# Layer-1 weight loading in the edge pass: merged DMAs, a respaced layout for the attention vectors, and a new schedule slot for the load

A Trainium2 kernel in raw Bass, reviewed for correctness before it was run.

## The reference

~~~python
import numpy as np
import jax
import jax.numpy as jnp
def _softmax(x, axis=-1):
    return jax.nn.softmax(x, axis=axis)
def _gelu(x):
    return jax.nn.gelu(x, approximate=True)
def _silu(x):
    return jax.nn.silu(x)
def _sigmoid(x):
    return jax.nn.sigmoid(x)
def _layernorm(x, axis=-1, eps=1e-05):
    m = jnp.mean(x, axis=axis, keepdims=True)
    v = jnp.var(x, axis=axis, keepdims=True)
    return (x - m) / jnp.sqrt(v + eps)
def _scatter_add(tgt, idx, src, axis=0):
    return tgt.at[idx].add(src)
def _segment_sum(src, seg, n):
    return jax.ops.segment_sum(src, seg, n)
kernel_name = 'mk_adj_resnorm_d2_adj_r2_a765ba'
def setup_inputs(seed: int=0):
    np.random.seed(seed)
    _w = jnp.asarray
    def _rec_inputs():
        import jax
        import jax.numpy as jnp
        _gk = jax.random.key(seed)
        x = -0.0005207 + 1.001 * jax.random.normal(jax.random.fold_in(_gk, 1), (2048, 256), jnp.float32)
        _w = (1.0 + jnp.arange(2048, dtype=jnp.float32)) ** (-0.5)
        _w = _w / _w.mean()
        _pij = jnp.clip(0.00195312 * _w[:, None] * _w[None, :], 0.0, 1.0)
        _a = jax.random.uniform(jax.random.fold_in(_gk, 2), (2048, 2048)) < _pij
        adj = _a.astype(jnp.int32)
        return (x, adj)
    x, adj = _rec_inputs()
    def _L0_gnn_setup():
        import jax, jax.numpy as jnp
        import numpy as np
        HEAD_SIZE = 8
        QK_DIM = 256
        V_DIM = 256
        N = 2048
        ATT_DIM = QK_DIM // HEAD_SIZE
        SCALE = ATT_DIM ** (-0.5)
        NEG_FILL = jnp.float32(-9000000000000000.0)
        key = jax.random.key(seed)
        k1, k2, k3, k4 = jax.random.split(key, 4)
        x1 = jax.random.normal(k1, (N, QK_DIM), dtype=jnp.float32)
        x2 = jax.random.normal(k2, (N, QK_DIM), dtype=jnp.float32)
        v = jax.random.normal(k3, (N, V_DIM), dtype=jnp.float32)
        adj = jax.random.randint(k4, (N, N), 0, 2, dtype=jnp.int32)
        return {'x1': x1, 'x2': x2, 'v': v, 'adj': adj}
    _L0_gnn_all = _L0_gnn_setup()
    _L0_gnn_in = {k: v for k, v in _L0_gnn_all.items() if k in ('x2', 'v')}
    del _L0_gnn_all
    def _L1_gnn_setup():
        import jax, jax.numpy as jnp
        import numpy as np
        B, IN_F, OUT_F, H = (1024, 256, 256, 8)
        D = OUT_F // H
        key = jax.random.key(seed)
        ks = jax.random.split(key, 4)
        x = jax.random.normal(ks[0], (B, IN_F), dtype=jnp.float32)
        W_w = jax.random.normal(ks[1], (OUT_F, IN_F), dtype=jnp.float32) * (1.0 / np.sqrt(IN_F))
        W_b = jnp.zeros((OUT_F,), dtype=jnp.float32)
        a = jax.random.normal(ks[2], (2 * D, 1), dtype=jnp.float32) * 0.1
        adj = jax.random.randint(ks[3], (B, B), 0, 2, dtype=jnp.int32)
        return {'x': x, 'adj': adj, 'W_w': W_w, 'W_b': W_b, 'a': a}
    _L1_gnn_all = _L1_gnn_setup()
    _L1_gnn_in = {k: v for k, v in _L1_gnn_all.items() if k in ('W_w', 'W_b', 'a')}
    del _L1_gnn_all
    return {'x': x, 'adj': adj, 'L0_gnn_x2': _L0_gnn_in['x2'], 'L0_gnn_v': _L0_gnn_in['v'], 'L1_gnn_W_w': _L1_gnn_in['W_w'], 'L1_gnn_W_b': _L1_gnn_in['W_b'], 'L1_gnn_a': _L1_gnn_in['a']}
def reference(x, adj, L0_gnn_x2, L0_gnn_v, L1_gnn_W_w, L1_gnn_W_b, L1_gnn_a):
    import jax
    import jax.numpy as jnp
    def _L0_gnn_ref(x1, x2, v, adj):
        import jax, jax.numpy as jnp
        import numpy as np
        HEAD_SIZE = 8
        QK_DIM = 256
        V_DIM = 256
        N = 2048
        ATT_DIM = QK_DIM // HEAD_SIZE
        SCALE = ATT_DIM ** (-0.5)
        NEG_FILL = jnp.float32(-9000000000000000.0)
        n = x1.shape[0]
        q = x1.reshape(n, HEAD_SIZE, -1).transpose(1, 0, 2) * SCALE
        k = x2.reshape(n, HEAD_SIZE, -1).transpose(1, 0, 2)
        vv = v.reshape(n, HEAD_SIZE, -1).transpose(1, 0, 2)
        scores = jnp.einsum('hnd,hmd->hnm', q, k)
        scores = jnp.where(adj > 0, scores, NEG_FILL)
        attn = jax.nn.softmax(scores, axis=-1)
        out = jnp.einsum('hnm,hmd->hnd', attn, vv)
        return out.transpose(1, 0, 2).reshape(n, -1)
    def _L1_gnn_ref(x, adj, W_w, W_b, a):
        import jax, jax.numpy as jnp
        import numpy as np
        B, IN_F, OUT_F, H = (1024, 256, 256, 8)
        D = OUT_F // H
        Bn = x.shape[0]
        h = (x @ W_w.T + W_b).reshape(Bn, H, D)
        a_src, a_dst = (a[:D, 0], a[D:, 0])
        s_src = jnp.einsum('bhd,d->bh', h, a_src)
        s_dst = jnp.einsum('bhd,d->bh', h, a_dst)
        e = jax.nn.leaky_relu(s_src[:, None, :] + s_dst[None, :, :], negative_slope=0.2)
        e = jnp.where(adj[:, :, None] == 0, jnp.float32(-1000000000.0), e)
        attn = jax.nn.softmax(e, axis=1)
        h_prime = jnp.einsum('ijh,jhd->ihd', attn, h).reshape(Bn, H * D)
        return jax.nn.elu(h_prime)
    x = _layernorm(x + _L0_gnn_ref(x, L0_gnn_x2, L0_gnn_v, adj), axis=-1)
    x = _layernorm(x + _L1_gnn_ref(x, adj, L1_gnn_W_w, L1_gnn_W_b, L1_gnn_a), axis=-1)
    return x
_drawn_inputs = setup_inputs
def setup_inputs(seed=0):
    import zlib
    import numpy as np
    out = dict(_drawn_inputs(seed))
    spreads = {'L1_gnn_W_b': (0.0, 0.1)}
    factors = {}
    for name, (base, spread) in spreads.items():
        noise = np.random.default_rng([zlib.crc32(name.encode()), seed]).standard_normal(out[name].shape)
        drawn = base * np.exp(spread * noise) if base else spread * noise
        out[name] = jnp.asarray(drawn.astype(out[name].dtype))
    for name, factor in factors.items():
        out[name] = (out[name] * factor).astype(out[name].dtype)
    return out
~~~

## The kernel before

This version passed the check below.

Parts that the change does not touch are left out, as marked.

~~~python
from contextlib import ExitStack
import concourse.bass as bass
from concourse import mybir
F32 = mybir.dt.float32
BF16 = mybir.dt.bfloat16
I32 = mybir.dt.int32
I16 = mybir.dt.int16
ALU = mybir.AluOpType
ACT = mybir.ActivationFunctionType
AX_X = mybir.AxisListType.X
ts = bass.ts
P = 128
H = 8
SLOPE = 0.2
EPS = 1e-5
NEG0 = 9000000000000000.0
NEG1 = 1000000000.0
STEPS = (1 + 3 * H + 5, 1 + 5 * H + 8)
ELU_AT = 1 + 5 * H + 1
BIG = 2.0 ** 100
TINY = 1e-30
TOP = 8
RUN = 16
RING = (24, 44)
TURNED = 24
WEIGHTED = (3, 10)
PLACES_AHEAD = 64
CHUNKS = (16, 8, 6, 5, 5, 4, 4, 4, 4, 4, 3, 3, 3, 3, 3, 3)
SEGS = (16,) + (8,) * 2 + (4,) * 7 + (2,) * 6
BIG_TILE = 0
GROUPS = ((1,), (0,), (10, 11, 12, 13), (6, 7, 8, 9), (4, 5), (2, 3), (14, 15))
KEEP = (24, 0, 16, 16, 24, 24, 16)
BIG_GROUP = 1
REACH = (32, 128, 32, 32, 32, 32, 32)
RUN_ON = 10
LAND_ON = 4
TURN_ON = 7
AHEAD = 1.5
FORESIGHT = 0.1
V_FIRST = 15
LATER = {"rows": 20.0, ("weigh", 0): 20.0, ("sums", 0): 2.0, ("fill", 0): 2.0, "flags": -20.0, "evac": 5.0, ("diagonal", 0): 5.0,
# ... lines 42 to 135 left out
class Order:
    def __init__(self):
        self.stages, self.last = {}, {}
    def put(self, engine, time, rank, stage, *after, lag=0.08, holds=None, frees=None):
        after = {a for a in after if a}
        rank += LATER.get(stage[:2], LATER.get(stage[0], 0.0))
# ... lines 142 to 195 left out
def all_stages(plan):
    NG, NK, NQ = len(GROUPS), len(plan.order), plan.n_chunks
# ... lines 198 to 219 left out
    def list_stages(g):
        n, k0, rank = len(GROUPS[g]), plan.k0[g], g - AHEAD
        for k in range(k0, k0 + n):
            big = plan.order[k] == BIG_TILE
            put("SP", 0.5, rank, ("load", k), ("sign", k - 2) if k >= 2 else None, lag=5.0)
            put("ACT", 2.5, rank - 0.2, ("sign", k), ("load", k), last_rows(k - 2) if k >= 2 else None)
            for p in range(parts_of[k]):
                time = (3.0 if big else 0.66 if parts_of[k] == 4 else 1.25) + (2.5 if big else (0.8 if KEEP[g] == 16 else 1.2) if p == parts_of[k] - 1 else 0.0)
                kept_free = g and not big and p == parts_of[k] - 1
                put("DVE", time, rank, ("rows", k, p, parts_of[k]), ("sign", k), ("pack", g - 1) if kept_free else None, ("check", g - 1 - (g - 1 == BIG_GROUP)) if kept_free else None)
        put("ACT", 0.4, rank - 0.2, ("count", g), ("sign", k0 + n - 1))
        put("POOL", 0.25, rank, ("filled", g), ("sign", k0 + n - 1))
# ... lines 232 to 250 left out
    def gather_stages(layer, g):
        for q in range(plan.q0[g], plan.q0[g] + plan.C[g]):
# ... lines 253 to 255 left out
            else:
                after += [("store", NK - 1), ("weigh",) + where[len(where) // 2 - 1], ("back", 1, plan.behind(q) - 1) if plan.behind(q) else None,
                          ("turn", 1, plan.behind(q, TURN_ON) - 1) if plan.behind(q, TURN_ON) else None]
            put("POOL", 1.25, 100 * layer + g, ("gather", layer, q), *after, lag=2.0 if layer else 3.1)
    def edge_stages(layer, g):
        n, rank = layer * NG + g, 100 * layer + g
# ... lines 262 to 299 left out
    def tile_stages(layer, k, rank):
        end = last_sums(layer, k)
        if layer == 0:
# ... lines 303 to 310 left out
            put("ACT", 0.45, rank - 0.3, ("evac", k), ("project", k), ("store", k - 2) if k >= 2 else None)
            put("SP", 0.5, rank - 2, ("store", k), ("evac", k), lag=2.2)
            g = plan.group_of_k(k)
            if k == plan.k0[g] + len(GROUPS[g]) - 1:
                put("POOL", 0.7, rank - 0.3, ("spread", g), ("evac", k))
        else:
            put("DVE", 0.7, rank - 0.2, ("norm_a", k), end, ("emit", k - 4) if k >= 4 else ("normed", NK - 4 + k))
            put("ACT", 0.9, rank - 0.3, ("elu", k), ("norm_a", k), ("norm_b", k - 2) if k >= 2 else None)
            put("DVE", 0.95, rank - 0.2, ("norm_b", k), ("elu", k))
            put("ACT", 1.0, rank - 0.3, ("spread_of_b", k), ("norm_b", k))
            if k % 2:
                put("ACT", 0.5, rank - 0.3, ("guess", k // 2), ("spread_of_b", k))
                put("DVE", 0.8, rank - 0.3, ("refine", k // 2), ("guess", k // 2))
            put("ACT", 0.6, rank - 0.3, ("emit", k), ("refine", k // 2), ("out", k - 2) if k >= 2 else None)
            put("SP", 0.5, rank - 2, ("out", k), ("emit", k), lag=2.2)
    put("SP", 0.0, 0.0, ("v",), lag=18.0)
    put("SP", 9.5, 0.5, ("w",), ("load", 4), lag=4.0)
    put("PE", 2.2, 0.0, ("sum_w",), ("w",), ("copy_mean", 0))
    put("ACT", 0.7, 0.0, ("copy_w",), ("sum_w",))
    put("POOL", 5.8, 0.0, ("split_b",), ("copy_w",))
    for g in range(NG):
        put("SP", 0.5 if g > 1 else 0.0, g - 1.0 if g > 1 else 0.0, ("x", g), ("load", max(plan.k0[g] + len(GROUPS[g]) - 1, 5)) if g > 1 else None, lag=5.0 if g > 1 else (10.0, 12.0)[g])
    for j in range(4):
        put("PE", 2.5 if j < 3 else 1.6, 0.0, ("mean_v", j), ("v",))
    put("ACT", 0.45, 0.0, ("copy_mean", 0), ("mean_v", 3))
    for g in range(NG):
        list_stages(g)
        gather_stages(0, g)
        edge_stages(0, g)
    for k in range(NK):
        tile_stages(0, k, plan.group_of_k(k))
    for g in range(NG):
# ... lines 343 to 365 left out
def general_pass(nc, block, x, xT, adj, kT, v, wT, w_b, a, out, sdT_dram, needed, out_stored, seen):
    N, C = x.shape
    D = C // H
    NT = N // P
    NB = N // 512
    SCALE = float(D) ** -0.5
    with ExitStack() as ctx:
        def sb(name, shape, dt=F32):
            return ctx.enter_context(nc.sbuf_tensor(name, shape, dt))
        def psum(name, shape):
            return ctx.enter_context(nc.psum_tensor(name, shape, F32))
        def sem(name):
            return ctx.enter_context(nc.semaphore(name))
# ... lines 379 to 415 left out
        S = [{n: sem(f"{n}{layer}") for n in names} for layer in range(2)]
# ... lines 417 to 427 left out
        def _(sp):
            for stored in out_stored:
                sp.wait_ge(stored, 16 * (NT // 2))
            with sp.If(seen["sp"] > 0):
# ... lines 432 to 434 left out
                sp.dma_start(wT_sb[:], wT.rearrange("(k p) c -> p k c", p=P)).then_inc(loaded, 16)
                sp.dma_start(bias_row[:], w_b.rearrange("(a c) -> a c", a=1)).then_inc(loaded, 16)
                sp.dma_start(a_b[:], a.rearrange("k b -> b k").to_broadcast([P, 2 * D])).then_inc(loaded, 16)
                sp.wait_ge(sd_copied, NT)
                sp.wait_ge(norm_ready, 1)
                sp.dma_start(sdT_dram, sdT[:]).then_inc(sd_stored, 16)
                sp.wait_ge(sd_stored, 16)
                sp.dma_start(big[:], sdT_dram.rearrange("(a h) n -> a h n", a=1).to_broadcast([P, H, N])).then_inc(layer1_loaded, 16)
                sp.wait_ge(norm_ready, 2)
                sp.dma_start(out.rearrange("(t p) c -> p t c", p=P), res[:]).then_inc(out_done, 16)
# ... lines 445 to 466 left out
        def _(pe):
            with pe.If(pe.value_load(needed, min_val=0, max_val=1) > 0):
# ... lines 469 to 472 left out
                for layer in range(2):
# ... lines 474 to 476 left out
                    if layer == 1:
                        pe.wait_ge(norm_ready, 1)
                        for t in range(NT):
# ... lines 480 to 487 left out
                            for k in range(2):
                                nc.tensor.matmul(ps_m[:, 0:C], xt_sb[:, k, :], wT_sb[:, k, :], start=(k == 0), stop=False)
                            nc.tensor.matmul(ps_m[:, 0:C], ones_row[:], bias_row[:], start=False, stop=True).then_inc(h_ready, 1)
                        for t in range(NT):
                            pe.wait_ge(hstep, 4 * (t + 1))
# ... lines 493 to 560 left out
        def _(dve):
            with dve.If(seen["dve"] > 0):
# ... lines 563 to 565 left out
                for layer in range(2):
# ... lines 567 to 569 left out
                    if layer == 1:
                        hs = Steps(dve, hstep)
                        for t in range(NT):
                            dve.wait_ge(h_copied, t + 1)
                            for k, dst in ((0, ssrc), (1, sdst)):
                                hs.wait()
                                hs.did(nc.vector.tensor_tensor(att[:].rearrange("p (h d) -> p h d", d=D), val[:, t, :].rearrange("p (h d) -> p h d", d=D),
                                                               a_b[:, k * D:(k + 1) * D].unsqueeze(1).to_broadcast([P, H, D]), ALU.mult))
                                hs.wait()
                                hs.did(nc.vector.tensor_reduce(dst[:, t, :], att[:].rearrange("p (h d) -> p h d", d=D), AX_X, ALU.add))
                    with dve.Fori(0, NT) as t:
# ... lines 581 to 586 left out
                        for h in range(H):
# ... lines 588 to 600 left out
                            st.wait()
                            nc.vector.tensor_reduce(nmax[:], score[:], AX_X, ALU.max, negate=True).then_inc(s["max_ready"], 1)
                            dve.wait_ge(s["probs_ready"], n + 2)
                            st.did(nc.vector.reciprocal(rinv[:], rsum[:]))
# ... lines 605 to 640 left out
def edge_pass(nc, block, x, adj, kv, w_nat, wT, w_b, a, out, table, needed, out_stored):
    seen = {}
    N, C = x.shape
    D = C // H
    NT = N // P
    D1 = D + 1
    CV = H * D1
    CG = CV + H
    CX = CG + H
    SCALE = float(D) ** -0.5
    plan = Plan()
    NG = len(GROUPS)
    MAXG = max(len(g) for g in GROUPS)
    MAXK = max(KEEP)
    M0 = TOP * SEGS[BIG_TILE] * 2
    with ExitStack() as ctx:
        def sb(name, shape, dt=F32):
            return ctx.enter_context(nc.sbuf_tensor(name, shape, dt))
        def psum(name, shape):
            return ctx.enter_context(nc.psum_tensor(name, shape, F32))
        def sem(name):
            return ctx.enter_context(nc.semaphore(name))
        ident = sb("e_ident", [P, P])
        identb = sb("e_identb", [P, P], BF16)
        row_no = sb("e_row_no", [P, P])
        mean_w = sb("e_mean_w", [P, P])
        below = sb("e_below", [P, P])
        edge_at = sb("e_edge_at", [P, 16])
        place_no = sb("e_place_no", [P, MAXK])
        tile_base = sb("e_tile_base", [P, NT])
        caps = sb("e_caps", [P, NT])
        part_no = sb("e_part_no", [P, 1])
        first_rows = sb("e_first_rows", [P, 1], I32)
        a_diag = sb("e_a_diag", [P, 2, 2 * H])
        w_sb = sb("e_w_sb", [P, 2, C])
        w_flat = w_sb[0:3].rearrange("p k c -> p (k c)")
        b_less = w_flat[:, 0:CX]
        b_parts = w_flat[:, CX:CX + CX // 2].bitcast(BF16)
        onesb = w_flat[:, CX + CX // 2:CX + CX // 2 + P // 2].bitcast(BF16)
        less = w_flat[:, 2 * C - 2:2 * C]
        w_ext = sb("e_w_ext", [P, 2, CX])
        b_row = sb("e_b_row", [3, CX])
        b_col = sb("e_b_col", [P, 2])
        xres = sb("e_xres", [P, NT, C])
        left = sb("e_left", [P, 2, 2, MAXG, C])
        diagonal = sb("e_diagonal", [P, 3, P])
        mean_row = sb("e_mean_row", [P, CV])
        x_sums = sb("e_x_sums", [P, 2, NT])
        x_sum = sb("e_x_sum", [P, 2])
# ... lines 690 to 735 left out
        pens = sb("e_pens", [P, plan.pens_width], BF16)
        ring = sb("e_ring", [P, RING[0], C + CV])
        ring_flat = ring[:].rearrange("p r c -> p (r c)")
        rings = [ring, ring_flat[:, 0:RING[1] * CG].rearrange("p (r c) -> p r c", c=CG)]
        v_all = ring_flat[:, RING[0] * (C + CV) - NT * CV:]
        prod = sb("e_prod", [P, 2, 2 * C])
        score = sb("e_score", [P, 2, 18, H])
# ... lines 743 to 745 left out
        weight_t = sb("e_weight_t", [P, P])
        weighted_0 = sb("e_weighted", [P, WEIGHTED[0], 2 * CV])
        left_flat = left[:].rearrange("p a b k c -> p (a b k c)")
        weighted = [weighted_0[:, i, :] for i in range(WEIGHTED[0])] + [left_flat[:, C + i * 2 * CV:C + (i + 1) * 2 * CV] for i in range(WEIGHTED[1] - WEIGHTED[0])]
        rden = sb("e_rden", [P, H])
        y = sb("e_y", [P, 4, C])
# ... lines 752 to 775 left out
        S = {}
# ... lines 777 to 837 left out
        def _(sp):
# ... lines 839 to 844 left out
                n, k0, _, _ = lens(g)
                t0 = GROUPS[g][0]
                sp.dma_start(xres[:, k0:k0 + n, :], x[t0 * P:(t0 + n) * P, :].rearrange("(t p) c -> p t c", p=P)).then_inc(x_loaded[g], 16)
            load_adj(0)
            load_adj(1)
            load_x(1)
            sp.dma_start(v_all.rearrange("p (t c) -> p t c", c=CV), kv[:, C:C + CV].rearrange("(t p) c -> p t c", p=P)).then_inc(s("v_loaded"), 16)
            load_adj(2)
            load_adj(3)
            for stage in stages:
                if stage[0] == "load" and stage[1] >= 4:
                    load_adj(stage[1])
                elif stage[0] == "w":
                    sp.wait_ge(s("cleared"), 4)
                    sp.dma_start(w_sb[:], w_nat.rearrange("(k p) c -> p k c", p=P)).then_inc(s("w_loaded"), 16)
                    for o in range(2):
                        sp.dma_start(b_col[:, o:o + 1], w_b[o * P:(o + 1) * P].rearrange("(p a) -> p a", a=1)).then_inc(s("w_loaded"), 16)
                    for k in range(2):
                        sp.dma_start(w_ext[:, k, 0:CV].rearrange("p (h e) -> p h e", e=D1)[:, :, 0:D], wT[k * P:(k + 1) * P, :].rearrange("p (h d) -> p h d", d=D)).then_inc(s("w_loaded"), 16)
                    for p in range(3):
                        sp.dma_start(b_row[p:p + 1, 0:CV].rearrange("p (h e) -> p h e", e=D1)[:, :, 0:D], w_b.rearrange("(a h d) -> a h d", a=1, d=D)).then_inc(s("w_loaded"), 16)
                    for h in range(H):
                        rows = slice(h % 4 * D, h % 4 * D + D)
                        sp.dma_start(a_diag[rows, h // 4, h:h + 1], a[D:2 * D, :]).then_inc(s("w_loaded"), 16)
                        sp.dma_start(a_diag[rows, h // 4, H + h:H + h + 1], a[0:D, :]).then_inc(s("w_loaded"), 16)
                elif stage[0] == "x" and stage[1] >= 2:
                    load_x(stage[1])
                elif stage[0] == "store":
                    k = stage[1]
                    t = plan.order[k]
                    sp.wait_ge(s("row_ready"), k + 1)
                    sp.dma_start(table[t * P:(t + 1) * P, :], hx[:, k % 2, :]).then_inc(table_stored[k % 2], 16)
                elif stage[0] == "out":
                    k = stage[1]
                    t = plan.order[k]
                    if k == NT - 1:
                        seen["sp"] = sp.value_load(needed, min_val=0, max_val=1)
                    sp.wait_ge(s("emitted"), k + 1)
                    sp.dma_start(out[t * P:(t + 1) * P, :], y_out[:, k % 2, :]).then_inc(out_stored[k % 2], 16)
        @block.gpsimd
        def _(pool):
            own = Steps(pool, s("pool_step"))
            nc.gpsimd.iota(val_codes[:, 0, :], pattern=[[1, N]], base=1, channel_multiplier=0, allow_small_or_imprecise_dtypes=True).then_inc(s("const_ready"), 1)
            own.did(nc.gpsimd.iota(first_rows[:], pattern=[[0, 1]], base=P * plan.order[0], channel_multiplier=1))
            own.did(nc.gpsimd.memset(ident[:], 0.0))
# ... lines 890 to 893 left out
            nc.gpsimd.affine_select(out=ident[:], in_=ident[:], compare_op=ALU.not_equal, fill=1.0, base=0,
                                    pattern=[[-1, P]], channel_multiplier=1).then_inc(s("const_ready"), 1)
            nc.gpsimd.iota(edge_at[:], pattern=[[P, 16]], base=0, channel_multiplier=1, allow_small_or_imprecise_dtypes=True).then_inc(s("const_ready"), 1)
            nc.gpsimd.iota(place_no[:], pattern=[[1, MAXK]], base=0, channel_multiplier=0, allow_small_or_imprecise_dtypes=True).then_inc(s("const_ready"), 1)
            nc.gpsimd.iota(row_no[:], pattern=[[1, P]], base=1, channel_multiplier=0, allow_small_or_imprecise_dtypes=True).then_inc(s("const_ready"), 1)
            nc.gpsimd.iota(sign_row[:, :, 1], pattern=[[0, NT]], base=1, channel_multiplier=1, allow_small_or_imprecise_dtypes=True).then_inc(s("const_ready"), 1)
            nc.gpsimd.iota(part_no[:], pattern=[[0, 1]], base=0, channel_multiplier=1, allow_small_or_imprecise_dtypes=True).then_inc(s("const_ready"), 1)
            for k, t in enumerate(plan.order):
                nc.gpsimd.memset(tile_base[:, k:k + 1], float(P * plan.c_first[t])).then_inc(s("const_ready"), 1)
            nc.gpsimd.indirect_dma_start(out=xres[:, 0, :], out_offset=None, in_=x, in_offset=bass.IndirectOffsetOnAxis(ap=first_rows[:], axis=0)).then_inc(x_loaded[0], 16)
            pool.wait_ge(s("const_ready"), 3)
            nc.gpsimd.tensor_copy(identb[:], ident[:]).then_inc(s("const_ready"), 1)
            nc.gpsimd.memset(kth[:], 0.0).then_inc(s("const_ready"), 1)
            nc.gpsimd.memset(mean_w[:], 1.0 / N).then_inc(s("const_ready"), 1)
            own.did(nc.gpsimd.memset(flags[:], 0.0))
            nc.gpsimd.memset(a_diag[:], 0.0).then_inc(s("cleared"), 1)
            nc.gpsimd.memset(w_ext[:, :, 0:CV], 0.0).then_inc(s("cleared"), 1)
            nc.gpsimd.memset(b_row[:, 0:CV], 0.0).then_inc(s("cleared"), 1)
            pool.wait_ge(s("cleared"), 3)
            nc.gpsimd.memset(b_row[:, 0:CV].rearrange("p (h e) -> p h e", e=D1)[:, :, D:D1], 1.0).then_inc(s("cleared"), 1)
            nc.gpsimd.memset(eps[:], EPS).then_inc(s("const_ready"), 1)
            nc.gpsimd.memset(minus_half[:], -0.5).then_inc(s("const_ready"), 1)
            for k, t in enumerate(plan.order):
                nc.gpsimd.memset(caps[:, k:k + 1], float(P * CHUNKS[t]) + 0.75).then_inc(s("const_ready"), 1)
            for stage in stages:
                if stage[0] == "gather":
                    _, layer, q = stage
                    if q >= RING[layer]:
                        pool.wait_ge(s("weighted_ready"), plan.batch_of[layer, q - RING[layer]] + 1)
                    if layer == 0:
                        pool.wait_ge(s("found"), plan.found_by(q))
# ... lines 925 to 950 left out
                elif stage[0] == "shift":
                    k = stage[1]
                    one = slice(k % 4, k % 4 + 1)
                    pool.wait_ge(s("var_ready"), k + 1)
                    at_least(pool, "normed", k - 3)
# ... lines 956 to 963 left out
                elif stage[0] == "split_b":
# ... lines 965 to 968 left out
                    for j in range(2):
                        own.did(nc.gpsimd.tensor_copy(b_parts, b_row[:]))
                        own.wait()
                        own.did(nc.gpsimd.tensor_scalar(b_less, b_parts, less[:, j:j + 1], None, ALU.mult))
                        own.wait()
                        own.did(nc.gpsimd.tensor_tensor(b_row[:], b_row[:], b_less, ALU.add))
                        own.wait()
                    nc.gpsimd.tensor_copy(b_parts, b_row[:]).then_inc(s("bias_split"), 1)
                elif stage[0] == "filled":
                    g = stage[1]
# ... lines 979 to 981 left out
                elif stage[0] == "flags":
# ... lines 983 to 988 left out
                    own.wait()
                    rels = rel[:, g % 2, 0:C_g].unsqueeze(2).to_broadcast([P, C_g, H])
                    ends = rel_end[:, g % 2, 0:C_g].unsqueeze(2).to_broadcast([P, C_g, H])
                    to = [flags[:, g % 2, i, H:(C_g + 1) * H].rearrange("p (c h) -> p c h", h=H) for i in range(2)]
                    own.did(nc.gpsimd.tensor_scalar(to[0], rels, 0.0, -BIG, ALU.is_equal, ALU.mult))
# ... lines 994 to 1018 left out
        def _(act):
            own = Steps(act, s("act_step"))
            nc.scalar.preload_act_table_set("natural_log_exp_and_others")
            for stage in stages:
# ... lines 1023 to 1034 left out
                elif stage[0] == "check":
                    g = stage[1]
                    n, k0, _, _ = lens(g)
                    K = KEEP[g]
# ... lines 1039 to 1060 left out
                elif stage[0] == "copy_pens":
                    g, i = stage[1:3]
                    CH = plan.C[g] * H
# ... lines 1064 to 1073 left out
                elif stage[0] == "copy_w":
                    act.wait_ge(s("w_summed"), 1)
                    for k in range(2):
                        nc.scalar.copy(w_ext[:, k, CV:CX], pj[:, k * 2 * H:(k + 1) * 2 * H]).then_inc(s("w_ready"), 1)
                    nc.scalar.copy(b_row[:, CV:CX], pj[0:3, 4 * H:6 * H]).then_inc(s("w_ready"), 1)
                elif stage[0] == "copy_mean":
                    act.wait_ge(s("mean_summed"), stage[1] + 1)
                    at_least(act, "sums_read", stage[1] * NT)
                    nc.scalar.activation(mean_row[:], pj[:, 0:CV], ACT.Copy, scale=(1.0, 1.0 / N)[stage[1]]).then_inc(s("mean_ready"), 1)
                elif stage[0] == "exp":
                    _, layer, g = stage
                    n = layer * NG + g
                    CH = plan.C[g] * H
# ... lines 1087 to 1136 left out
                elif stage[0] == "guess":
                    j = stage[1]
                    two = slice(j % 2 * 2, j % 2 * 2 + 2)
                    act.wait_ge(s("const_ready"), N_CONST)
                    own.did(nc.scalar.activation(log_var[:, two], squares[:, two], ACT.Ln, bias=eps[:], scale=1.0 / C))
# ... lines 1142 to 1152 left out
        def _(pe):
            for stage in stages:
                if stage[0] == "prefix":
# ... lines 1156 to 1160 left out
                    if g == BIG_GROUP + 1:
                        pe.wait_ge(s("slots_copied"), CHUNKS[BIG_TILE])
                    nc.tensor.matmul(pl[:, 0:n], below[:], signs[:, k0:k0 + n], start=True, stop=True).then_inc(s("off_summed"), 1)
                elif stage[0] == "move":
                    g = stage[1]
                    n, k0, q0, C_g = lens(g)
                    W = width(g)
# ... lines 1168 to 1170 left out
                    for c in range(C_g):
                        i = plan.tile_in_group(g, c)
                        to = pl[:, c * W:(c + 1) * W]
                        nc.tensor.matmul(to, sel(q0 + c), slot_hi[:, g % 2, i * W:(i + 1) * W], start=True, stop=False)
                        last = nc.tensor.matmul(to, sel(q0 + c), slot_lo[:, g % 2, i * W:(i + 1) * W], start=False, stop=True)
                    last.then_inc(s("list_moved"), 1)
                elif stage[0] == "move_big":
# ... lines 1178 to 1185 left out
                    bank = place_banks[c % 2]
                    nc.tensor.matmul(bank[:, 0:M0], sel(q), rank0[:], start=True, stop=True)
                    nc.tensor.matmul(bank[:, M0:2 * M0], sel(q), hi0[:], start=True, stop=False)
                    nc.tensor.matmul(bank[:, M0:2 * M0], sel(q), lo0[:], start=False, stop=True).then_inc(s("slots_moved"), 1)
                elif stage[0] == "turn_pens":
                    g, i = stage[1:3]
                    CH, X = plan.C[g] * H, REACH[g]
# ... lines 1193 to 1196 left out
                    for which in plan.pen_turns[g][i]:
                        some = flags[:, g % 2, which, :]
                        if which == 0:
                            nc.tensor.matmul(pt[0:CH, at:at + X], some[:, 0:CH], identb[:, P - X:P], start=True, stop=True)
                            at += X
                        nc.tensor.matmul(pt[0:CH, at:at + P], some[:, H:H + CH], identb[:], start=True, stop=True)
                        last = nc.tensor.matmul(pt[0:CH, at + P:at + P + X], some[:, 2 * H:2 * H + CH], identb[:, 0:X], start=True, stop=True)
                        at += P + X
                    last.then_inc(s("edges_turned"), 1)
                elif stage[0] == "turn_edges":
                    _, q, m = stage
                    pe.wait_ge(s("const_ready"), N_CONST)
                    turn_bank_free(pe, stage)
                    for j in range(m):
                        last = nc.tensor.matmul(pt[:, j * P:(j + 1) * P], sel(q + j), identb[:], start=True, stop=True)
                    last.then_inc(s("edges_turned"), 1)
                elif stage[0] == "sum_w":
                    pe.wait_ge(s("mean_ready"), 1)
                    pe.wait_ge(s("w_loaded"), 16 * (8 + 2 * H))
                    for k in range(2):
                        for o in range(2):
                            nc.tensor.matmul(pj[:, k * 2 * H:(k + 1) * 2 * H], w_sb[:, o, k * P:(k + 1) * P], a_diag[:, o, :], start=(o == 0), stop=(o == 1))
                    for o in range(2):
                        last = nc.tensor.matmul(pj[0:3, 4 * H:6 * H], b_col[:, o:o + 1].to_broadcast([P, 3]), a_diag[:, o, :], start=(o == 0), stop=(o == 1))
                    last.then_inc(s("w_summed"), 1)
                elif stage[0] == "mean_v":
                    j = stage[1]
                    if j == 0:
                        pe.wait_ge(s("const_ready"), N_CONST)
                        pe.wait_ge(s("v_loaded"), 16)
                    for t in range(j * NT // 4, (j + 1) * NT // 4):
                        last = nc.tensor.matmul(pj[:, 0:CV], mean_w[:], v_all[:, t * CV:(t + 1) * CV], start=(t == 0), stop=(t == NT - 1))
                    if j == 3:
                        last.then_inc(s("mean_summed"), 1)
                elif stage[0] == "mean_h":
                    pe.wait_ge(s("h_ready"), NT)
                    pe.wait_ge(s("columns_summed"), 1)
                    nc.tensor.matmul(pj[:, 0:CV], manyb, b_parts[:, 0:CV], start=True, stop=False)
                    for j in range(2):
                        last = nc.tensor.matmul(pj[:, 0:CV], x_sum[:, j:j + 1].to_broadcast([P, P]), w_ext[:, j, 0:CV], start=False, stop=(j == 1))
                    last.then_inc(s("mean_summed"), 1)
                elif stage[0] == "queries":
# ... lines 1239 to 1251 left out
                elif stage[0] == "turn_src":
# ... lines 1253 to 1256 left out
                    for c in range(C_g):
                        k = k0 + plan.tile_in_group(g, c)
                        last = nc.tensor.matmul(pt[:, c * 3 * H:(c + 1) * 3 * H], sel(q0 + c), upper(src_parts[:, :, k, :]), start=True, stop=True)
                    last.then_inc(s("src_turned"), 1)
                elif stage[0] == "turn":
                    _, layer, g = stage
                    n = layer * NG + g
                    CH = plan.C[g] * H
# ... lines 1265 to 1271 left out
                elif stage[0] == "back":
                    _, layer, g = stage
                    n = layer * NG + g
                    CH = plan.C[g] * H
                    pe.wait_ge(s("exp_ready"), n + 1)
                    nc.tensor.transpose(softmax[bank_of(n)][:, 0:CH], weight_t[0:CH, :], ident[0:CH, 0:CH]).then_inc(s("weight_turned"), 1)
                elif stage[0] == "fill":
# ... lines 1279 to 1282 left out
                    at_least(pe, "sums_read", n - 1)
                    nc.tensor.matmul(po[n % 2][:, 0:CV], diagonal[:, n % 3, :], mean_row[:], start=True, stop=False)
                elif stage[0] == "sums":
                    _, layer, g, i = stage
# ... lines 1287 to 1289 left out
                    for j in range(m):
# ... lines 1291 to 1300 left out
                        else:
                            pe.wait_ge(s("chosen"), q + 1)
                        last = nc.tensor.matmul(po[n % 2][:, 0:CV], selection(layer, q, 1)[:, 0, :], weighted[plan.weighed_into(b)][:, j * CV:(j + 1) * CV], start=False, stop=final)
                    if plan.reports[b]:
                        last.then_inc(s("sums_done"), 1)
# ... lines 1306 to 1328 left out
                elif stage[0] == "bad_sum":
                    pe.wait_ge(s("bad_ready"), 1)
                    pe.wait_ge(s("mean_ready"), 2)
                    nc.tensor.matmul(pj[:, 0:5 * NT], mean_w[:], bad[:].rearrange("p a t -> p (a t)"), start=True, stop=True).then_inc(s("bad_summed"), 1)
        @block.vector
        def _(dve):
# ... lines 1335 to 1339 left out
            def divide(n, k):
# ... lines 1341 to 1344 left out
                st.wait()
                v.tensor_tensor(by_head(y[:, k % 4, :]), sums[:, :, 0:D], rden[:].unsqueeze(2).to_broadcast([P, H, D]), ALU.mult).then_inc(s("sums_read"), 1)
                dve.wait_ge(s("sums_read"), n + 1)
            st.did(v.memset(score[:], 0.0))
            dve.wait_ge(s("const_ready"), 1)
            st.did(v.tensor_copy(val_codes[:, 1, :], val_codes[:, 0, :]))
            for stage in stages:
# ... lines 1352 to 1416 left out
                elif stage[0] == "place":
                    g = stage[1]
                    n, k0, _, _ = lens(g)
                    K, W = width(g) - 3, width(g)
# ... lines 1421 to 1435 left out
                elif stage[0] == "pack":
                    g = stage[1]
                    n, k0, _, _ = lens(g)
                    K, W = width(g) - 3, width(g)
# ... lines 1440 to 1450 left out
                elif stage[0] == "find":
# ... lines 1452 to 1464 left out
                    else:
                        K, W = KEEP[g], width(g)
# ... lines 1467 to 1491 left out
                elif stage[0] == "score":
# ... lines 1493 to 1520 left out
                    else:
# ... lines 1522 to 1525 left out
                        while c < C_g:
                            at = (q0 + c) % RING[1]
                            m = min(C_g - c, RING[1] - at)
                            st.did(v.tensor_tensor(score[:, n % 2, 1 + c:1 + c + m, :], src[:, q0 + c:q0 + c + m, :], rings[1][:, at:at + m, CV:CG], ALU.add))
                            c += m
                        st.wait()
                        sc = score[:, n % 2, 1:1 + C_g, :]
                        v.scalar_tensor_tensor(out=sc, in0=sc, scalar=SLOPE, in1=sc, op0=ALU.mult, op1=ALU.max).then_inc(s("scores_ready"), 1)
                elif stage[0] == "scan":
                    _, layer, g = stage
                    n = layer * NG + g
                    CH, X = plan.C[g] * H, REACH[g]
# ... lines 1538 to 1567 left out
                elif stage[0] == "weigh":
# ... lines 1569 to 1577 left out
                    if had is not None:
                        dve.wait_ge(s("sums_done"), plan.reports_by(had))
                    v.tensor_tensor(weighted[plan.weighed_into(b)][:, 0:m * CV].rearrange("p (c h d) -> p c h d", c=m, d=D1), rings[layer][:, at:at + m, lo:lo + CV].rearrange("p c (h d) -> p c h d", d=D1),
                                    softmax[bank_of(n)][:, c0 * H:(c0 + m) * H].rearrange("p (c h) -> p c h", h=H).unsqueeze(3).to_broadcast([P, m, H, D1]), ALU.mult).then_inc(s("weighted_ready"), 1)
                elif stage[0] == "norm":
                    k = stage[1]
# ... lines 1584 to 1587 left out
                elif stage[0] == "normed" and ends_layer(stage[1]):
                    k = stage[1]
                    one = slice(k % 4, k % 4 + 1)
                    dve.wait_ge(s("normed"), k)
                    dve.wait_ge(s("shift_ready"), k + 1)
# ... lines 1593 to 1605 left out
                elif stage[0] == "refine":
                    j = stage[1]
                    two = slice(j % 2 * 2, j % 2 * 2 + 2)
                    if j == NT // 2 - 1:
                        seen["dve"] = dve.value_load(needed, min_val=0, max_val=1)
# ... lines 1611 to 1618 left out
                    dve.wait_ge(s("refined"), j + 1)
                elif stage[0] == "column_sums":
                    dve.wait_ge(s("turns_copied"), turns_before["turn_norm", NT - 1] + 1)
                    dve.wait_ge(s("slots_moved"), CHUNKS[BIG_TILE])
                    st.did(v.memset(manyb, float(N)))
                    v.tensor_reduce(x_sum[:], x_sums[:], AX_X, ALU.add).then_inc(s("columns_summed"), 1)
                    st.wait()
                elif stage[0] == "needed":
                    dve.wait_ge(s("bad_summed"), 1)
                    st.did(v.tensor_reduce(bad_sum[:], pj[0:1, 0:5 * NT], AX_X, ALU.add))
                    st.wait()
                    st.did(v.tensor_scalar(needed, bad_sum[:], 0.0, None, ALU.is_gt))
                    st.wait()
    return seen
N_BELOW = 2
N_LIST = 26
N_CONST = 45
def resnorm_gnn(nc, x, xT, adj, kv, kT, v, w_nat, wT, w_b, a, out, table, sdT_dram):
    with nc.sbuf_tensor("needed", [1, 1], I32) as needed:
        with nc.semaphore("out_stored_even") as even, nc.semaphore("out_stored_odd") as odd:
            with nc.Block() as block:
                seen = edge_pass(nc, block, x, adj, kv, w_nat, wT, w_b, a, out, table, needed[:], [even, odd])
                general_pass(nc, block, x, xT, adj, kT, v, wT, w_b, a, out, sdT_dram, needed[:], [even, odd], seen)
def kernel(x, adj, L0_gnn_x2, L0_gnn_v, L1_gnn_W_w, L1_gnn_W_b, L1_gnn_a):
    import numpy as np
    import concourse.bacc as bacc
    from concourse.bass_utils import run_bass_kernel_spmd
    nc = bacc.Bacc("TRN2", target_bir_lowering=False, num_devices=1)
    x, x2, v, w = (np.asarray(t) for t in (x, L0_gnn_x2, L0_gnn_v, L1_gnn_W_w))
    by_head = v.reshape(v.shape[0], H, -1)
    kv = np.concatenate([x2, np.concatenate([by_head, np.ones_like(by_head[:, :, :1])], axis=2).reshape(v.shape[0], -1)], axis=1)
    laid_out = {
        "x": x, "xT": x.T, "adj": adj, "kv": kv, "kT": x2.T, "v": v,
        "w_nat": w, "wT": w.T, "w_b": L1_gnn_W_b, "a": L1_gnn_a,
    }
    arrays, args = {}, []
    for name, arr in laid_out.items():
        arr = np.ascontiguousarray(arr)
        arrays[f"in_{name}"] = arr
        args.append(nc.dram_tensor(f"in_{name}", arr.shape, mybir.dt.from_np(arr.dtype), kind="ExternalInput").ap())
    N, C = x.shape
    args.append(nc.dram_tensor("out_0", x.shape, F32, kind="ExternalOutput").ap())
    args.append(nc.dram_tensor("table", (N, C + 2 * H), F32, kind="Internal").ap())
    args.append(nc.dram_tensor("sdT_dram", (H, N), F32, kind="Internal").ap())
# ... lines 1663 to 1665 left out
~~~

## The change

The change cuts the DMAs that bring in the second layer's weights, bias and attention vectors from 24 to 13, so that the SP queue spends less time issuing them. The block-diagonal matrix of attention vectors gets a second view with a row step of 20, in which heads `i` and `4 + i` share a column, so one broadcast DMA fills both. The bias column and the three bias rows each become one DMA. The load also loses its tie to the fifth adjacency tile, and its cost and latency in the schedule model are set again.

~~~diff
--- before.py
+++ after.py
@@ -323,9 +323,9 @@
                 put("DVE", 0.8, rank - 0.3, ("refine", k // 2), ("guess", k // 2))
             put("ACT", 0.6, rank - 0.3, ("emit", k), ("refine", k // 2), ("out", k - 2) if k >= 2 else None)
             put("SP", 0.5, rank - 2, ("out", k), ("emit", k), lag=2.2)
     put("SP", 0.0, 0.0, ("v",), lag=18.0)
-    put("SP", 9.5, 0.5, ("w",), ("load", 4), lag=4.0)
+    put("SP", 6.0, 0.5, ("w",), lag=14.0)
     put("PE", 2.2, 0.0, ("sum_w",), ("w",), ("copy_mean", 0))
     put("ACT", 0.7, 0.0, ("copy_w",), ("sum_w",))
     put("POOL", 5.8, 0.0, ("split_b",), ("copy_w",))
     for g in range(NG):
@@ -670,9 +670,11 @@
         tile_base = sb("e_tile_base", [P, NT])
         caps = sb("e_caps", [P, NT])
         part_no = sb("e_part_no", [P, 1])
         first_rows = sb("e_first_rows", [P, 1], I32)
-        a_diag = sb("e_a_diag", [P, 2, 2 * H])
+        a_spread = sb("e_a_diag", [P, 2 * DIAG_STEP])
+        a_diag = a_spread[:, 0:4 * H].rearrange("p (o c) -> p o c", o=2)
+        a_places = a_spread[:].rearrange("p (o x) -> p o x", x=DIAG_STEP)
         w_sb = sb("e_w_sb", [P, 2, C])
         w_flat = w_sb[0:3].rearrange("p k c -> p (k c)")
         b_less = w_flat[:, 0:CX]
         b_parts = w_flat[:, CX:CX + CX // 2].bitcast(BF16)
@@ -856,18 +858,15 @@
                     load_adj(stage[1])
                 elif stage[0] == "w":
                     sp.wait_ge(s("cleared"), 4)
                     sp.dma_start(w_sb[:], w_nat.rearrange("(k p) c -> p k c", p=P)).then_inc(s("w_loaded"), 16)
-                    for o in range(2):
-                        sp.dma_start(b_col[:, o:o + 1], w_b[o * P:(o + 1) * P].rearrange("(p a) -> p a", a=1)).then_inc(s("w_loaded"), 16)
+                    sp.dma_start(b_col[:].unsqueeze(2), w_b.rearrange("(o p a) -> p o a", p=P, a=1), allow_slow_non_contiguous=True).then_inc(s("w_loaded"), 16)
                     for k in range(2):
                         sp.dma_start(w_ext[:, k, 0:CV].rearrange("p (h e) -> p h e", e=D1)[:, :, 0:D], wT[k * P:(k + 1) * P, :].rearrange("p (h d) -> p h d", d=D)).then_inc(s("w_loaded"), 16)
-                    for p in range(3):
-                        sp.dma_start(b_row[p:p + 1, 0:CV].rearrange("p (h e) -> p h e", e=D1)[:, :, 0:D], w_b.rearrange("(a h d) -> a h d", a=1, d=D)).then_inc(s("w_loaded"), 16)
-                    for h in range(H):
-                        rows = slice(h % 4 * D, h % 4 * D + D)
-                        sp.dma_start(a_diag[rows, h // 4, h:h + 1], a[D:2 * D, :]).then_inc(s("w_loaded"), 16)
-                        sp.dma_start(a_diag[rows, h // 4, H + h:H + h + 1], a[0:D, :]).then_inc(s("w_loaded"), 16)
+                    sp.dma_start(b_row[:, 0:CV].rearrange("p (h e) -> p h e", e=D1)[:, :, 0:D], w_b.rearrange("(a h d) -> a h d", a=1, d=D).to_broadcast([3, H, D])).then_inc(s("w_loaded"), 16)
+                    for i in range(4):
+                        for j in range(2):
+                            sp.dma_start(a_places[i * D:(i + 1) * D, :, j * H + i:j * H + i + 1], a[(1 - j) * D:(2 - j) * D, :].unsqueeze(1).to_broadcast([D, 2, 1]), allow_slow_non_contiguous=True).then_inc(s("w_loaded"), 16)
                 elif stage[0] == "x" and stage[1] >= 2:
                     load_x(stage[1])
                 elif stage[0] == "store":
                     k = stage[1]
@@ -905,9 +904,9 @@
             nc.gpsimd.tensor_copy(identb[:], ident[:]).then_inc(s("const_ready"), 1)
             nc.gpsimd.memset(kth[:], 0.0).then_inc(s("const_ready"), 1)
             nc.gpsimd.memset(mean_w[:], 1.0 / N).then_inc(s("const_ready"), 1)
             own.did(nc.gpsimd.memset(flags[:], 0.0))
-            nc.gpsimd.memset(a_diag[:], 0.0).then_inc(s("cleared"), 1)
+            nc.gpsimd.memset(a_spread[:], 0.0).then_inc(s("cleared"), 1)
             nc.gpsimd.memset(w_ext[:, :, 0:CV], 0.0).then_inc(s("cleared"), 1)
             nc.gpsimd.memset(b_row[:, 0:CV], 0.0).then_inc(s("cleared"), 1)
             pool.wait_ge(s("cleared"), 3)
             nc.gpsimd.memset(b_row[:, 0:CV].rearrange("p (h e) -> p h e", e=D1)[:, :, D:D1], 1.0).then_inc(s("cleared"), 1)
@@ -1211,9 +1210,9 @@
                         last = nc.tensor.matmul(pt[:, j * P:(j + 1) * P], sel(q + j), identb[:], start=True, stop=True)
                     last.then_inc(s("edges_turned"), 1)
                 elif stage[0] == "sum_w":
                     pe.wait_ge(s("mean_ready"), 1)
-                    pe.wait_ge(s("w_loaded"), 16 * (8 + 2 * H))
+                    pe.wait_ge(s("w_loaded"), 16 * N_W)
                     for k in range(2):
                         for o in range(2):
                             nc.tensor.matmul(pj[:, k * 2 * H:(k + 1) * 2 * H], w_sb[:, o, k * P:(k + 1) * P], a_diag[:, o, :], start=(o == 0), stop=(o == 1))
                     for o in range(2):
@@ -1630,8 +1629,10 @@
                     st.did(v.tensor_scalar(needed, bad_sum[:], 0.0, None, ALU.is_gt))
                     st.wait()
     return seen
 N_BELOW = 2
+N_W = 13
+DIAG_STEP = 20
 N_LIST = 26
 N_CONST = 45
 def resnorm_gnn(nc, x, xT, adj, kv, kT, v, w_nat, wT, w_b, a, out, table, sdT_dram):
     with nc.sbuf_tensor("needed", [1, 1], I32) as needed:
~~~

## The check

The check is the build for the chip, then a run in the instruction-level simulator with its race detector on. The run must end, and the outputs must be finite and agree with the reference within bounds. The ways it can end:

A. it passes
B. a data race: two accesses to the same memory (SBUF, PSUM or DRAM) that nothing orders, a PSUM bank conflict among them
C. a semaphore race: a wait that different increments can meet, or an increment or clear that is not ordered with a wait and can change what the wait sees
D. deadlock or hang: instructions wait on each other for ever, whether the build finds the cycle, the simulator stops, or the run times out
E. NaN or inf turns up in an output or on the way
F. wrong values: finite, but they differ from the reference by more than the check allows
G. a read of memory that was never written or still holds another tile's data, or an access out of bounds
H. the build refuses the kernel: no space, an operand or instruction that the hardware rules do not allow, or a check of the builder such as low-precision accumulation
I. the chip stops the program with an error

## The review, before the run

**Layout of `a_spread`.** This is the riskiest arithmetic. `a_diag` views columns 0..31 as `o*16 + c`. The old code wrote head h = 4o+i at row block i. The `a[D:2*D]` half went to flat column 16o + 4o + i = 20o + i, and the `a[0:D]` half to 20o + 8 + i.

The new view `a_places` has step `DIAG_STEP` = 20, and column `j*H + i` gives 20o + 8j + i. With j=0 the source is `a[D:2D]`, with j=1 it is `a[0:D]`, so both match. The largest column is 20+8+3 = 31, inside the 32 that `a_diag` reads. The tensor is 40 wide, so the rearrange by 20 divides evenly. The memset now covers all of `a_spread[:]`, so no unwritten byte reaches the matmul.

**Overlap among the eight DMAs.** Different `i` means different partitions. For one `i`, j=0 writes columns i and 20+i, and j=1 writes 8+i and 28+i. These are disjoint by element. Their spans interleave, so only a detector working by bounding box would object.

**Other shapes.**
- `w_b.rearrange("(o p a) -> p o a", p=P, a=1)` is [128, 2, 1] and reads index o*128+p, as the two old DMAs did. `b_col[:].unsqueeze(2)` matches.
- The `b_row` source [1, 8, 32] broadcast to [3, 8, 32] matches the three-partition destination. `general_pass` already uses the same form for `big`.
- `.unsqueeze(1).to_broadcast([D, 2, 1])` repeats only a source. No destination element is named twice.

**Counts.** The DMAs on `w_loaded` number 1 (`w_sb`) + 1 (`b_col`) + 2 (`w_ext`) + 1 (`b_row`) + 8 = 13 = `N_W`. `sum_w` waits for `16 * N_W` = 208, the full total, so no partial completion can satisfy it. No other wait on `w_loaded` is visible.

**Order against the clears.** `sp.wait_ge(s("cleared"), 4)` still precedes every load. The four increments are `a_spread`, `w_ext`, `b_row` and the ones in `b_row`. They come from Pool's preamble, which in the lines shown waits only on Pool's own increments.

**Reuse of `w_sb`.** `b_parts` and `b_less` alias its first three partitions and are written in `split_b`. That stage is placed after `copy_w`, whose `w_summed` wait follows the matmuls that read `w_sb`. The chain is unchanged.

**Schedule and deadlock.** Dropping `("load", 4)` lets the model place `w` before loads 2 and 3. The real SP program still issues `load_adj(2)` and `load_adj(3)` first. By the model, those need signs 0 and 1.

Sign 0 and sign 1 depend only on loads 0 and 1, already issued. `copy_w` cannot be placed ahead of them on ACT. `sum_w` follows `copy_mean`, which the model puts after v's 18 µs lag plus about 9 µs of `mean_v`. So PE waiting on `w_loaded` cannot block what SP needs. The old form waited on more, through sign 2 and the first rows.

**PSUM `pj`.** `sum_w` still waits `mean_ready` ≥ 1 before overwriting the mean. `copy_w` reads after `w_summed`. The guards on `move_big`'s `place_banks` are hidden. A reordering there could overwrite `pj` too early only if an engine relied on position rather than a wait.

**Space.** The tensor grows from 128 to 160 bytes per partition. The 32 extra bytes matter only if SBUF is full to the brim. Element alignment of later tensors holds.

**Numerics.** The same values reach the same matmuls in the same order.

**Least trusted place.** The keyword `allow_slow_non_contiguous=True` appears nowhere else in the visible code. If the builder lacks it, or rejects the 4-byte strided patterns anyway, the build stops. It looks like an answer to a known builder rule: once the size-1 dim is dropped, the `b_col` source steps 128 and the `a_places` destination steps 20. After that comes the reshuffled stage order acting on hidden lines.

Chances: A 0.81, B 0.05, C 0.01, D 0.03, E 0.01, F 0.02, G 0.01, H 0.05, I 0.01.

Forecast: A

## The result

The version passed the check. It also gave the right result on a Trainium2 chip.

## An earlier try

An earlier version of this change was refused by the build:

~~~text
ValueError: Your last dimension for in_w_b ap.ap=[[1, 128], [128, 2]] isn't contiguous! This results in O(n) DMAs for 1 element each. Fix or silence with `dma_start(..., allow_slow_non_contiguous=True)` or `with nc.allow_non_contiguous_dma(reason=...)`, which add [1, 1] padding
  line 1664, in kernel: resnorm_gnn(nc, *args)
  line 1641, in resnorm_gnn: seen = edge_pass(nc, block, x, adj, kv, w_nat, wT, w_b, a, out, table, needed[:], [even, odd])
  line 839, in edge_pass: @block.sync
  line 862, in _: sp.dma_start(b_col[:].unsqueeze(2), w_b.rearrange("(o p a) -> p o a", p=P, a=1)).then_inc(s("w_loaded"), 16)
~~~

From that version to this one:

~~~diff
--- before.py
+++ after.py
@@ -853,25 +853,25 @@
             sp.dma_start(v_all.rearrange("p (t c) -> p t c", c=CV), kv[:, C:C + CV].rearrange("(t p) c -> p t c", p=P)).then_inc(s("v_loaded"), 16)
             load_adj(2)
             load_adj(3)
             for stage in stages:
                 if stage[0] == "load" and stage[1] >= 4:
                     load_adj(stage[1])
                 elif stage[0] == "w":
                     sp.wait_ge(s("cleared"), 4)
                     sp.dma_start(w_sb[:], w_nat.rearrange("(k p) c -> p k c", p=P)).then_inc(s("w_loaded"), 16)
-                    sp.dma_start(b_col[:].unsqueeze(2), w_b.rearrange("(o p a) -> p o a", p=P, a=1)).then_inc(s("w_loaded"), 16)
+                    sp.dma_start(b_col[:].unsqueeze(2), w_b.rearrange("(o p a) -> p o a", p=P, a=1), allow_slow_non_contiguous=True).then_inc(s("w_loaded"), 16)
                     for k in range(2):
                         sp.dma_start(w_ext[:, k, 0:CV].rearrange("p (h e) -> p h e", e=D1)[:, :, 0:D], wT[k * P:(k + 1) * P, :].rearrange("p (h d) -> p h d", d=D)).then_inc(s("w_loaded"), 16)
                     sp.dma_start(b_row[:, 0:CV].rearrange("p (h e) -> p h e", e=D1)[:, :, 0:D], w_b.rearrange("(a h d) -> a h d", a=1, d=D).to_broadcast([3, H, D])).then_inc(s("w_loaded"), 16)
                     for i in range(4):
                         for j in range(2):
-                            sp.dma_start(a_places[i * D:(i + 1) * D, :, j * H + i:j * H + i + 1], a[(1 - j) * D:(2 - j) * D, :].unsqueeze(1).to_broadcast([D, 2, 1])).then_inc(s("w_loaded"), 16)
+                            sp.dma_start(a_places[i * D:(i + 1) * D, :, j * H + i:j * H + i + 1], a[(1 - j) * D:(2 - j) * D, :].unsqueeze(1).to_broadcast([D, 2, 1]), allow_slow_non_contiguous=True).then_inc(s("w_loaded"), 16)
                 elif stage[0] == "x" and stage[1] >= 2:
                     load_x(stage[1])
                 elif stage[0] == "store":
                     k = stage[1]
                     t = plan.order[k]
                     sp.wait_ge(s("row_ready"), k + 1)
                     sp.dma_start(table[t * P:(t + 1) * P, :], hx[:, k % 2, :]).then_inc(table_stored[k % 2], 16)
                 elif stage[0] == "out":
                     k = stage[1]
~~~

## Which parts matter

Each of these was run through the same check:

- the change without its part at lines 860 to 869 (from `for o in range(2):`) of the kernel before: failed with a semaphore race ("SemaphoreRace: PE (I-2267) waits for semaphore $140 e_w_loaded >= 208, which can be met by SP (I-61) (incremented it to 16), SP (I-62) (incremented it to 32), SP (I-63) (incremented it to 48), SP (I-64) (incremented it to 64), SP (I-65) (incremented it to 80), SP (I-66) (incremented it to 96), SP (I-67) (incremented it to 112), SP (I-68) (incremented it to 128), SP (I-69) (incremented it to 144), SP (I-70) (incremented it to 160), SP (I-71) (incremented it to 176), SP (I-72) (incremented it to 192), SP (I-73) (incremented it to 208) and also by SP (I-72)")
- the change without its part at lines 909 to 909 (from `nc.gpsimd.memset(a_diag[:], 0.0).then_inc(s("cleared"), 1)`) of the kernel before: passed the check
- the change without its part at lines 1215 to 1215 (from `pe.wait_ge(s("w_loaded"), 16 * (8 + 2 * H))`) of the kernel before: deadlocked ("DeadlockException: Deadlock detected! / simulate(): machine quiescent with 42 timeline(s) still parked — deadlock: /   core 0 I-1247: parked on SemWait { wait: SyncWait { sync_type: semaphore, id: 175, ant_name: Some("e_w_summed"), wait_mode: sem_ge_imm, wait_value: Some(1), wait_reg: None }, receive_overhead_ns: 8 }")

## Why

The change holds because four things agree: how many DMAs feed `w_loaded`, the value PE waits for, the column arithmetic of the new view, and the form the builder accepts for strided loads.

**Count against wait.** The `w` stage issues 1 (`w_sb`) + 1 (`b_col`) + 2 (`w_ext`) + 1 (`b_row`) + 4×2 (`a_places`) = 13 DMAs, each with `.then_inc(s("w_loaded"), 16)`. That totals 208, and PE waits for `16 * N_W` = 208. The wait takes the full sum, so no subset of the DMAs can meet it. The DMA page of the Trainium skill explains why only the full sum will do: an intermediate value does not tell which bytes have landed.

Both slips were run:
- With the old DMAs kept, 1+2+2+3+16 = 24 of them give 384 against a wait of 208. The check reported "SemaphoreRace: PE (I-2267) waits for semaphore $140 e_w_loaded >= 208".
- With the old wait kept, `16 * (8 + 2 * H)` = 384 is asked of DMAs that deliver 208. In PE's code for `sum_w`, this wait stands before the matmuls, and `last.then_inc(s("w_summed"), 1)` stands after them. PE stops at the wait and never reaches the increment. A waiter for that increment was reported parked: `ant_name: Some("e_w_summed")`, `wait_value: Some(1)`. ACT's `copy_w` opens with such a wait. Nothing was holding the missing increments back: they are not in the program.

**Layout.** `a_diag` reads flat column `o*16 + c`. For head 4o+i it needs columns 20o+i and 20o+8+i. `a_places` writes `20*o + j*8 + i`, with `a[(1 - j) * D:(2 - j) * D, :]` as source, so j=0 brings `a[D:2D]` and j=1 brings `a[0:D]`. The highest column is 31, the last that `a_diag` reads. A `DIAG_STEP` of 16 would put the second copy in head i's column rather than head 4+i's; not run.

**Clears.** `sp.wait_ge(s("cleared"), 4)` precedes all the loads of the `w` stage, so the zeros and the ones in `b_row` are in place first. Widening the memset to `a_spread[:]` is not needed for this check: the run that kept `a_diag[:]` passed. Columns 32 to 39 exist only so that the view divides into two rows of 20. No `a_places` DMA writes them and the matmuls do not read them.

**Unordered neighbours.** The eight `a_places` DMAs run with nothing between them. Different `i` take different partitions. For one `i`, the pairs {i, 20+i} and {8+i, 28+i} interleave but share no element. The race detector accepted this.

**Strided loads.** The earlier try was refused at `b_col`: "Your last dimension for in_w_b ap.ap=[[1, 128], [128, 2]] isn't contiguous!". The size-1 last dimension had been dropped, and what remained stepped by 128. `allow_slow_non_contiguous=True` settled it. That build stopped at `b_col`, so whether `a_places` also needs the flag is not run.

**Schedule.** In the schedule model, `("w",)` no longer waits for `("load", 4)`. The program still ended, so the new order does not hang. No run leaves this part out or shows a time, so its effect is not settled.

## On a chip

The result is reported right on a Trainium2 chip, so values and completion there are not left open; no timing is shown. On partition addressing, the Trainium skill's DMA page says an SBUF-side pattern whose later dimension steps whole partitions builds and runs but mis-addresses, and by the code `a_places` steps partitions only in dim 0.

## The review in hindsight

The forecast was right. Two steps decided it. One was the sum 1+1+2+1+8 = 13 = `N_W` set against the full wait of 208, which the two runs with one side of the pair left out confirm. The other was the flat column arithmetic, 20o+8j+i against `a_diag`'s `o*16 + c`.

The review was also right to single out `allow_slow_non_contiguous=True`. It derived that dropping the size-1 dimension leaves a source step of 128, and the refused build prints exactly that pattern.

One argument was sound but leaned on more than is needed: "The memset now covers all of `a_spread[:]`, so no unwritten byte reaches the matmul." The run with the narrower memset passed. The review's own statement that `a_diag` views columns 0..31, together with the matmuls reading only `a_diag`, already showed that clearing `a_diag[:]` is enough.

## What to carry to other kernels

When DMAs on one semaphore are merged or split, recount every `then_inc` over every loop trip and change the wait in the same edit. A wait below the total was reported as a semaphore race, and one above it as a deadlock. When a DMA is reshaped so that its last dimension has size 1, look at the step that remains after that dimension is dropped: here the builder refused a step of 128 until the flag was given, and the DMA page of the Trainium skill says such a pattern costs a descriptor per element. When one buffer has two views, write both as flat columns and check the clear against what is read.
